# A change to a kernel

A Trainium2 kernel in raw Bass. Each change is traced through the code before it is run; then its result is given, and at the end why.

## The inputs

The reference program's inputs, by name, type and shape:

~~~text
x: float32 [32, 56, 256]
ctx_2048: float32 [32, 1500, 256]
g_xattn: float32 [1]
g_ffn: float32 [1]
L0_xattn_Wq: float32 [256, 256]
L0_xattn_Wk: float32 [256, 256]
L0_xattn_Wv: float32 [256, 256]
L0_ffn_W_gate: float32 [16, 256]
L0_ffn_W_qkv: float32 [768, 256]
~~~

## The kernel

This version passes the check below. Parts that the changes do not touch are left out, as marked.

~~~python
from contextlib import ExitStack
import concourse.bass as bass
from concourse import mybir
F32 = mybir.dt.float32
F32R = mybir.dt.float32r
F16 = mybir.dt.float16
BF16 = mybir.dt.bfloat16
ALU = mybir.AluOpType
ACT = mybir.ActivationFunctionType
AX = mybir.AxisListType
P = 128
B, N, D = 32, 56, 256
M = 1500
H, DH = 32, 8
FH, FD = 16, 16
TILES = 12
MT = M // TILES
PAIRS = B // 2
HALF = 64
IC = D // P
G = 8
TRI = (H + 2) // 3
VW = DH + 1
PAIR_TILES = 2 * TILES
AHEAD_P, AHEAD_T = 3, 5
VB = 6
LN_EPS, RMS_EPS = 1e-5, 1e-6
MASKED = -3.0e38
def gated_attention_kernel(nc, x, ctx_in, g_xattn, g_ffn, wq, wk, wv, w_gate, w_qkv, out):
    with ExitStack() as stack:
        def sb(name, shape, dt=F32):
            return stack.enter_context(nc.sbuf_tensor(name, shape, dt))
        def psum(name, shape):
            return stack.enter_context(nc.psum_tensor(name, shape, F32))
        def sem(name):
            return stack.enter_context(nc.semaphore(name))
        S = psum("S", [P, 4, 512])
        PV = psum("PV", [P, 512])
        Y = psum("Y", [P, 512])
        XC = psum("XC", [P, 512])
        XK = psum("XK", [P, 512])
        x_ctx = XC[:, 0:256].rearrange("p (c m) -> p c m", c=IC)
        x_key = XK[:, 0:256].bitcast(F16).rearrange("p (c m) -> p c m", c=4)
        ident = sb("ident", [P, P])
        ident16 = sb("ident16", [P, P], F16)
# ... lines 46 to 50 left out
        gates = sb("gates", [P, 2])
        tg = sb("tg", [P, 2])
        wn_kv = sb("wn_kv", [P, 2, 2, D])
        wn_q = sb("wn_q", [P, 2, D])
        wn_qkv = sb("wn_qkv", [P, 6, D])
        wn_g = sb("wn_g", [FH, D])
        w_hi = sb("w_hi", [P, IC, 2, H, DH], F32R)
        w_lo = sb("w_lo", [P, IC, 2, H, DH], F32R)
        wq_t = sb("wq_t", [P, IC, D])
        wqkv_t = sb("wqkv_t", [P, IC, 3 * D])
        wg_t = sb("wg_t", [P, IC, FH])
        xs = sb("xs", [P, PAIRS, D])
        q_t = sb("q_t", [P, G, PAIRS + 1, P], F16)
        CH = 4
# ... lines 65 to 69 left out
        nt = sb("nt", [P, CH * H])
        xn = sb("xn", [P, CH, D])
        xn_t = sb("xn_t", [P, CH, IC, P])
        q_sb = sb("q_sb", [P, CH * H, DH])
        q_sq = sb("q_sq", [P, CH * H, DH])
        q_ms = sb("q_ms", [P, CH * H])
        q_ln = sb("q_ln", [P, CH * H])
        q_r = sb("q_r", [P, CH * H])
        q4 = sb("q4", [P, CH, G, 4, 32], F16)
        cx = sb("cx", [P, 2, TILES, D])
        cth = sb("cth", [P, 2, IC, P], F32R)
        ctl = sb("ctl", [P, 2, IC, P], F32R)
        v9 = sb("v9", [P, VB, 33 * VW + 8])
# ... lines 83 to 98 left out
        kt = sb("kt", [P, G, P], F16)
        q_bd = sb("q_bd", [P, 2, G, 4, N], F16)
        prob = sb("prob", [P, 2, H * N])
        pvs = sb("pvs", [P, 504])
        got = sb("got", [P, H * VW])
        rden = sb("rden", [P, H])
        att = sb("att", [P, H, DH])
# ... lines 106 to 123 left out
        vs_bd = sb("vs_bd", [P, 2, 2, 2, FD + 1])
        smax = sb("smax", [P, FH])
        sdif = sb("sdif", [P, FH, N])
        pr = sb("pr", [P, FH, HALF])
        pt = sb("pt", [P, 8, P])
        ry = sb("ry", [P, FH])
        yo = sb("yo", [P, FH, FD])
        s_mem, s_id, s_const, s_ld, s_wt, s_wc, s_tanh = map(sem, (
            "s_mem", "s_id", "s_const", "s_ld", "s_wt", "s_wc", "s_tanh"))
        s_vz = sem("s_vz")
        s_dc = sem("s_dc")
        ln_stat, ln_agg, ln_ve, ln_ln, ln_r0, ln_x = map(sem, (
            "ln_stat", "ln_agg", "ln_ve", "ln_ln", "ln_r0", "ln_x"))
        nw = sem("nw")
        q_tr, q_te, q_mm, q_cp, q_sqd, q_msd, q_lnd, q_r0, q_hat, q_hi, q_lo, q_t4, q_done = map(sem, (
            "q_tr", "q_te", "q_mm", "q_cp", "q_sqd", "q_msd", "q_lnd", "q_r0", "q_hat", "q_hi", "q_lo", "q_t4",
            "q_done"))
        ctx_loaded = [sem("ctx_loaded0"), sem("ctx_loaded1")]
        t1_done, cth_ready, ctl_ready, proj_done, sq_done, ms_done, me_done, kln_done, r0_done = map(sem, (
            "t1_done", "cth_ready", "ctl_ready", "proj_done", "sq_done", "ms_done", "me_done", "kln_done",
# ... lines 144 to 147 left out
        sca_done, scb_done, expa_done, expb_done, qbd_ready = map(sem, (
            "sca_done", "scb_done", "expa_done", "expb_done", "qbd_ready"))
# ... lines 150 to 158 left out
        def ffn_steps(eng, step):
            for u in range(-4, 2):
                step(u, u)
            with eng.Fori(0, (PAIRS - 6) // 2) as i:
                U = eng.snap(i * 2)
                for u in (2, 3):
                    step(u, U + u)
            for u in range(PAIRS - 4, PAIRS):
                step(u, u)
        def is_tile(t):
            return 0 <= t < PAIRS
        def ffn_store(sp):
            with sp.Fori(0, PAIRS) as t:
                sp.wait_ge(f_out, t + 1)
                for j in range(2):
                    sp.dma_start(out[bass.ds(t * 2 + j, 1)].rearrange("o n d -> (o n) d"),
                                 xs[HALF * j:HALF * j + N, bass.ds(t, 1)].rearrange("p o d -> p (o d)")
                                 ).then_inc(f_stored, 16)
            sp.wait_ge(f_stored, 16 * B)
        def ffn_gpsimd(pool):
            def build_k(T):
                pool.wait_ge(f_kst, T + 1)
                nc.gpsimd.tensor_tensor(
                    ks_bd[:], ks_t[:].rearrange("p (j o k) -> p j o k", j=2, o=1)[:, :, :, 0:N]
                    .broadcast_to((P, 2, 8, N)),
                    mask8[:].rearrange("p (j h o) -> p j h o", j=1, o=1).broadcast_to((P, 2, 8, N)), ALU.mult
                ).then_inc(f_ksb, 1)
            with pool.Fori(0, PAIRS) as t:
                build_k(t)
        def norm_estimate(act, which):
            act.wait_ge(ln_ve, which + 1)
            nc.scalar.activation(vln[:, which], ve[:, which], ACT.Ln).then_inc(ln_ln, 1)
            act.wait_ge(ln_ln, which + 1)
            nc.scalar.activation(rst[:, which], vln[:, which], ACT.Exp, scale=-0.5).then_inc(ln_r0, 1)
        def newton_step(dve, y, arg, tmp, base):
            nc.vector.tensor_tensor(tmp, y, y, ALU.mult).then_inc(nw, 1)
            dve.wait_ge(nw, base + 1)
            nc.vector.scalar_tensor_tensor(tmp, tmp, -0.5, arg, ALU.mult, ALU.mult).then_inc(nw, 1)
            dve.wait_ge(nw, base + 2)
            nc.vector.scalar_tensor_tensor(y, tmp, 1.5, y, ALU.add, ALU.mult).then_inc(nw, 1)
            dve.wait_ge(nw, base + 3)
        def layer_norm(dve, which, nw_base):
            for t in range(PAIRS):
                dve.wait_ge(ln_stat, which * PAIRS + t + 1)
                nc.vector.bn_aggr(mv[:, which, t], stats[:, which, t]).then_inc(ln_agg, 1)
            dve.wait_ge(ln_agg, (which + 1) * PAIRS)
            nc.vector.tensor_scalar(ve[:, which], mv[:, which, :, 1], LN_EPS, None, ALU.add).then_inc(ln_ve, 1)
            dve.wait_ge(ln_r0, which + 1)
            newton_step(dve, rst[:, which], ve[:, which], nt[:, 0:PAIRS], nw_base)
        def normed(dst, which, t):
            tile = bass.ds(t, 1)
            return nc.vector.tensor_scalar(
                dst, xs[:, tile].rearrange("p o d -> p (o d)"), mv[:, which, tile, 0], rst[:, which, tile],
                ALU.subtract, ALU.mult)
        def ffn_scalar(act):
            norm_estimate(act, 1)
            def gate_exp(T):
                act.wait_ge(f_gdif, T + 1)
                nc.scalar.activation(gexp[:], gdif[:], ACT.Exp, accum_out=gsum[:]).then_inc(f_gexp, 1)
            def x_out(T):
                act.wait_ge(f_t1, T + 1)
                nc.scalar.copy(xt2[:], x_ctx).then_inc(f_xt, 1)
            def probs_out(T):
                act.wait_ge(f_t3, T + 1)
                nc.scalar.copy(pt[:].rearrange("p (a h) q -> p a (h q)", a=2), S[:, 2:4]).then_inc(f_pt, 1)
            def values(t, T):
                act.wait_ge(f_vs, T + 1)
                for j in range(2):
                    for h in range(2):
                        tail = nc.scalar.copy(vs_bd[HALF * h:HALF * h + HALF, t % 2, j, h, 0:FD],
                                              vsh[HALF * j:HALF * j + HALF, t % 2])
                tail.then_inc(f_vsb, 1)
            def k_out(t, T):
                act.wait_ge(f_t2, T + 1)
                if t > 0:
                    act.wait_ge(f_ksb, T)
                nc.scalar.copy(ks_t[:], XC[:, 256:384]).then_inc(f_kst, 1)
            def score_exp(T):
                act.wait_ge(f_sdif, T + 1)
                nc.scalar.activation(pr[:, :, 0:N], sdif[:], ACT.Exp, scale=FD ** -0.5).then_inc(f_exp, 1)
            def q_out(t, T):
                act.wait_ge(f_q, T + 1)
                nc.scalar.copy(qt2[:, t % 2], XK[:, 0:256].rearrange("p (c m) -> p c m", c=2)).then_inc(f_qt, 1)
            def step(u, U):
                if is_tile(u + 3):
                    x_out(U + 3)
                if is_tile(u):
                    probs_out(U)
                if is_tile(u + 2):
                    k_out(u + 2, U + 2)
                if is_tile(u + 1):
                    values(u + 1, U + 1)
                    score_exp(U + 1)
                if is_tile(u + 3):
                    q_out(u + 3, U + 3)
                    gate_exp(U + 3)
            ffn_steps(act, step)
        def ffn_vector(dve):
            layer_norm(dve, 1, 3 + 3 * CH)
            def row(T):
                return xs[:, bass.ds(T, 1)].rearrange("p o d -> p (o d)")
# ... lines 260 to 289 left out
            def centre(t, T):
                scores = S[:, 0:2, 0:8 * N].rearrange("p c (h k) -> p c h k", h=8)
                dve.wait_ge(f_att, T + 1)
                nc.vector.tensor_reduce(smax[:].rearrange("p (c h) -> p c h", c=2), scores, AX.X, ALU.max
                                        ).then_inc(f_smax, 1)
                dve.wait_ge(f_smax, T + 1)
                if t > 0:
                    dve.wait_ge(f_exp, T)
                nc.vector.tensor_tensor(sdif[:].rearrange("p (c h) k -> p c h k", c=2), scores,
                                        smax[:].rearrange("p (c h o) -> p c h o", c=2, o=1)
                                        .broadcast_to((P, 2, 8, N)), ALU.subtract).then_inc(f_sdif, 1)
            def finish(T):
                got = PV[:, 0:FH * (FD + 1)].rearrange("p (h c) -> p h c", c=FD + 1)
                dve.wait_ge(f_y, T + 1)
                nc.vector.reciprocal(ry[:], got[:, :, FD]).then_inc(f_ry, 1)
                dve.wait_ge(f_ry, T * 2 + 1)
                nc.vector.tensor_tensor(yo[:], got[:, :, 0:FD], ry[:].rearrange("p (h o) -> p h o", o=1)
                                        .broadcast_to((P, FH, FD)), ALU.mult).then_inc(f_ry, 1)
                dve.wait_ge(f_ry, T * 2 + 2)
                nc.vector.tensor_tensor(row(T), row(T), yo[:].rearrange("p h d -> p (h d)"), ALU.add
                                        ).then_inc(f_out, 1)
            def step(u, U):
                if is_tile(u + 1):
                    centre(u + 1, U + 1)
                if is_tile(u + 4):
                    if u + 4 > 0:
                        dve.wait_ge(f_t1, U + 4)
                    normed(xn2[:], 1, U + 4).then_inc(f_xn, 1)
                if is_tile(u + 3):
                    gate(u + 3, U + 3)
                if is_tile(u):
                    finish(U)
# ... lines 322 to 325 left out
            def x_transpose(T):
                pe.wait_ge(f_xn, T + 1)
                for c in range(IC):
                    tail = nc.tensor.transpose(x_ctx[:, c], xn2[:, c * P:c * P + P], ident[:])
                tail.then_inc(f_t1, 1)
# ... lines 331 to 346 left out
            def k_transpose(t, T):
                pe.wait_ge(f_rep, T + 1)
                if t + 1 < PAIRS:
                    pe.wait_ge(f_xt, T + 2)
                nc.tensor.transpose(XC[:, 256:384], ks_rep[:].rearrange("p h d -> p (h d)"), ident[:]
                                    ).then_inc(f_t2, 1)
# ... lines 353 to 368 left out
            def prob_transpose(t, T):
                pe.wait_ge(f_exp, T + 1)
                for h in range(8):
                    tail = nc.tensor.transpose(S[:, 2 + h // 4, (h % 4) * P:(h % 4 + 1) * P],
                                               pr[:, 2 * h:2 * h + 2].rearrange("p a k -> p (a k)"), ident[:])
                tail.then_inc(f_t3, 1)
            def weigh2(t, T):
                pe.wait_ge(f_pt, T + 1)
                pe.wait_ge(f_vsb, T + 1)
                if t > 0:
                    pe.wait_ge(f_out, T)
                for h in range(8):
                    for j in range(2):
                        tail = nc.tensor.matmul(
                            PV[HALF * j:HALF * j + HALF, h * 2 * (FD + 1):(h + 1) * 2 * (FD + 1)],
                            pt[:, h, HALF * j:HALF * j + HALF], vs_bd[:, t % 2, j].rearrange("p h d -> p (h d)"),
                            start=True, stop=True)
                tail.then_inc(f_y, 1)
# ... lines 387 to 398 left out
                    weigh2(u, U)
            ffn_steps(pe, step)
        block = stack.enter_context(nc.Block())
        N_LOADS = 9
        @block.sync
        def _(sp):
            sp.wait_ge(s_mem, 1)
            for j in range(2):
                sp.dma_start(xs[HALF * j:HALF * j + N], x.rearrange("(p j) n d -> j n p d", j=2)[j]).then_inc(s_ld, 16)
            sp.dma_start(wn_q[:], wq.rearrange("(r p) i -> p r i", p=P)).then_inc(s_ld, 16)
            sp.dma_start(wn_kv[:, 0], wk.rearrange("(r p) i -> p r i", p=P)).then_inc(s_ld, 16)
            sp.dma_start(wn_kv[:, 1], wv.rearrange("(r p) i -> p r i", p=P)).then_inc(s_ld, 16)
            sp.dma_start(wn_qkv[:], w_qkv.rearrange("(r p) i -> p r i", p=P)).then_inc(s_ld, 16)
            sp.dma_start(wn_g[:], w_gate).then_inc(s_ld, 16)
            sp.dma_start(gates[:, 0:1], g_xattn.rearrange("(o a) -> o a", o=1).broadcast_to((P, 1))).then_inc(s_ld, 16)
            sp.dma_start(gates[:, 1:2], g_ffn.rearrange("(o a) -> o a", o=1).broadcast_to((P, 1))).then_inc(s_ld, 16)
            rows = ctx_in.rearrange("b (p t) d -> b p t d", t=TILES)
            for b in range(2):
                sp.dma_start(cx[0:MT, b], rows[b]).then_inc(ctx_loaded[b], 16)
            with sp.Fori(0, PAIRS - 1) as pair:
                for b in range(2):
                    sp.wait_ge(t1_done, pair * PAIR_TILES + TILES * (b + 1))
                    sp.dma_start(cx[0:MT, b], rows[bass.ds(pair * 2 + (2 + b), 1)].rearrange("o p t d -> (o p) t d")
                                 ).then_inc(ctx_loaded[b], 16)
            sp.wait_ge(t1_done, B * TILES - TILES)
            sp.dma_start(cx[0:MT, 0], rows[0]).then_inc(ctx_loaded[0], 16)
            ffn_store(sp)
        @block.gpsimd
        def _(pool):
            nc.gpsimd.memset(c_eps[:], RMS_EPS)
            nc.gpsimd.memset(c_half[:], -0.5)
            nc.gpsimd.memset(c_three[:], 1.5)
            nc.gpsimd.memset(ident[:], 0.0).then_inc(s_id, 1)
            pool.wait_ge(s_id, 1)
            nc.gpsimd.affine_select(out=ident[:], in_=ident[:], compare_op=ALU.not_equal, fill=1.0, base=0,
                                    pattern=[[-1, P]], channel_multiplier=1).then_inc(s_id, 1)
            nc.gpsimd.memset(causal[:], 0.0).then_inc(s_id, 1)
            pool.wait_ge(s_id, 3)
            nc.gpsimd.affine_select(out=causal[:], in_=causal[:], compare_op=ALU.is_ge, fill=MASKED, base=0,
                                    pattern=[[1, HALF]], channel_multiplier=-1).then_inc(s_id, 1)
            def build_q(par, pair):
                src = q_t[:, :, bass.ds(pair, 1), HALF * par:HALF * par + N]
                nc.gpsimd.tensor_tensor(
                    q_bd[:, par], src.rearrange("p g o n -> p g o n").broadcast_to((P, G, 4, N)),
                    mask_q[:].rearrange("p (o h) n -> p o h n", o=1).broadcast_to((P, G, 4, N)),
                    ALU.mult).then_inc(qbd_ready, 1)
            def keys_rsqrt(T, k):
                pool.wait_ge(ms_done, T + 1)
                nc.gpsimd.tensor_tensor(kme[:, k % 2], kms[:, k % 2], c_eps[:], ALU.add).then_inc(me_done, 1)
                pool.wait_ge(me_done, T + 1)
                pool.wait_ge(r0_done, T + 1)
                nc.gpsimd.tensor_tensor(kmh[:], kme[:, k % 2], c_half[:], ALU.mult)
                nc.gpsimd.tensor_tensor(kn1[:], kr0[:, k % 2], kr0[:, k % 2], ALU.mult).then_inc(newton, 1)
                pool.wait_ge(newton, T * 4 + 1)
                nc.gpsimd.tensor_tensor(kn2[:], kn1[:], kmh[:], ALU.mult).then_inc(newton, 1)
                pool.wait_ge(newton, T * 4 + 2)
                nc.gpsimd.tensor_tensor(kn3[:], kn2[:], c_three[:], ALU.add).then_inc(newton, 1)
                pool.wait_ge(newton, T * 4 + 3)
                nc.gpsimd.tensor_tensor(kr[:, k % 2], kn3[:], kr0[:, k % 2], ALU.mult).then_inc(newton, 1)
            pool.wait_ge(s_const, 1)
            pool.wait_ge(q_done, CH)
            build_q(0, 0)
            for k in range(AHEAD_P + 1):
                keys_rsqrt(k, k)
            with pool.Fori(0, PAIRS) as pair:
                T0 = pool.snap(pair * PAIR_TILES)
                for k in range(1, PAIR_TILES + 1):
                    keys_rsqrt(T0 + (k + AHEAD_P), k + AHEAD_P)
                    if k % TILES == 2:
                        par = k // TILES
                        build_q(1 - par, pair + par)
            ffn_gpsimd(pool)
        @block.scalar
        def _(act):
            act.wait_ge(s_ld, 16 * N_LOADS)
            nc.scalar.activation(tg[:], gates[:], ACT.Tanh).then_inc(s_tanh, 1)
            nc.scalar.preload_act_table_set("natural_log_exp_and_others")
            act.wait_ge(s_wt, 1)
            nc.scalar.copy(wq_t[:].rearrange("p c (r o) -> p c r o", r=2),
                           S[:, 2].rearrange("p (c r o) -> p c r o", c=IC, r=2)).then_inc(s_wc, 1)
            for n, bank in enumerate((S[:, 3], Y, XK)):
                nc.scalar.copy(wqkv_t[:, :, n * 256:n * 256 + 256].rearrange("p c (r o) -> p c r o", r=2),
                               bank[:].rearrange("p (c r o) -> p c r o", c=IC, r=2)).then_inc(s_wc, 1)
            nc.scalar.copy(wg_t[:], XC[:, 0:IC * FH].rearrange("p (c o) -> p c o", c=IC)).then_inc(s_wc, 1)
            norm_estimate(act, 0)
            with act.Fori(0, CH) as c:
                act.wait_ge(q_tr, c + 1)
                nc.scalar.copy(xn_t[:].rearrange("p (a u) c m -> p a (u c m)", a=2), S[:, 0:2]).then_inc(q_te, 1)
                act.wait_ge(q_mm, c + 1)
                nc.scalar.activation(q_sq[:].rearrange("p (a h) d -> p a (h d)", a=2), S[:, 2:4], ACT.Square,
                                     scale=DH ** -0.5).then_inc(q_sqd, 1)
                nc.scalar.copy(q_sb[:].rearrange("p (a h) d -> p a (h d)", a=2), S[:, 2:4]).then_inc(q_cp, 1)
                act.wait_ge(q_msd, c + 1)
                nc.scalar.activation(q_ln[:], q_ms[:], ACT.Ln).then_inc(q_lnd, 1)
                act.wait_ge(q_lnd, c + 1)
                nc.scalar.activation(q_r[:], q_ln[:], ACT.Exp, scale=-0.5).then_inc(q_r0, 1)
            def drain_projection(T, k):
                act.wait_ge(proj_done, T + 1)
                nc.scalar.copy(v9[:, k % VB, 0:H * VW].rearrange("p (h c) -> p h c", c=VW)[:, :, 0:DH],
                               Y[:, 256:512].rearrange("p (h d) -> p h d", d=DH))
                y_keys = Y[:, 0:256].rearrange("p (h d) -> p h d", d=DH)
                nc.scalar.activation(ksq[:, k % 2], y_keys, ACT.Square, scale=DH ** -0.5).then_inc(sq_done, 1)
                if k >= 2:
                    act.wait_ge(khat_done, T - 1)
                nc.scalar.copy(kc[:, k % 2], y_keys).then_inc(y_free, 1)
            def context_hi(T, k):
                act.wait_ge(t1_done, T + 1)
                nc.scalar.copy(cth[:, k % 2], x_ctx).then_inc(cth_ready, 1)
            def keys_estimate(T, k):
                act.wait_ge(me_done, T + 1)
                nc.scalar.activation(kln[:, k % 2], kme[:, k % 2], ACT.Ln).then_inc(kln_done, 1)
                act.wait_ge(kln_done, T + 1)
                nc.scalar.activation(kr0[:, k % 2], kln[:, k % 2], ACT.Exp, scale=-0.5).then_inc(r0_done, 1)
            def exps(T, k, half, scores, done):
                act.wait_ge(scores, T + 1)
                dst = prob[0:MT, k % 2, half * 896:half * 896 + 896].rearrange("p (a n) -> p a n", a=2)
                nc.scalar.activation(dst, S[0:MT, 2 * half:2 * half + 2, 0:448], ACT.Exp,
                                     scale=DH ** -0.5).then_inc(done, 1)
            act.wait_ge(q_cp, CH)
            nc.scalar.copy(kln[:, 0], q_ln[:, 0:H]).then_inc(expa_done, 1)
            nc.scalar.copy(kln[:, 1], q_ln[:, 0:H]).then_inc(expb_done, 1)
            context_hi(0, 0)
            for k in range(AHEAD_P):
# ... lines 522 to 525 left out
            def act_step(T, k, pair):
                drain_projection(T + 3, k + 3)
                if k and k % TILES == 0:
                    act.wait_ge(pv_done, pair * 2 + k // TILES)
                    nc.scalar.copy(pvs[:], PV[:, 0:504]).then_inc(pvs_ready, 1)
                exps(T, k, 0, sca_done, expa_done)
                context_hi(T + 5, k + 5)
                exps(T, k, 1, scb_done, expb_done)
                keys_estimate(T + 3, k + 3)
                if k and k % TILES == 0:
                    rows = slice(HALF * (k // TILES - 1), HALF * (k // TILES - 1) + N)
                    act.wait_ge(sel_done, pair * 2 + k // TILES)
                    nc.scalar.copy(got[rows], PV[rows, 0:H * VW]).then_inc(pv_free, 1)
            act_step(0, 0, 0)
            with act.Fori(0, PAIRS) as pair:
# ... lines 541 to 543 left out
            ffn_scalar(act)
        @block.vector
        def _(dve):
            nc.vector.memset(xs[:], 0.0)
            nc.vector.memset(cx[96:P], 0.0).then_inc(s_mem, 1)
            nc.vector.memset(v9[:], 1.0)
            nc.vector.memset(q_t[:, :, PAIRS], 0.0)
            nc.vector.memset(pr[:], 0.0)
            nc.vector.memset(vs_bd[:], 0.0).then_inc(s_vz, 1)
            dve.wait_ge(s_vz, 1)
            for h in range(2):
                nc.vector.memset(vs_bd[HALF * h:HALF * h + HALF, :, :, h, FD], 1.0)
            for h in range(FH):
                nc.vector.memset(first[:, h:h + 1], float(FH - h))
            dve.wait_ge(s_id, 4)
            nc.vector.tensor_copy(ident16[:], ident[:])
            nc.vector.tensor_reduce(mask4[:], ident[:].rearrange("p (q h d) -> p h q d", q=4, h=4), AX.XY,
                                    ALU.add).then_inc(s_dc, 1)
            nc.vector.tensor_reduce(mask8[:], ident[:].rearrange("p (h d) -> p h d", h=8), AX.X, ALU.add)
            nc.vector.tensor_copy(spread[:], ident[0:HALF, 0:N].rearrange("p (o k) -> p o k", o=1)
                                  .broadcast_to((HALF, 8, N)))
            dve.wait_ge(s_dc, 1)
            nc.vector.tensor_copy(mask_q[:], mask4[:].rearrange("p (h o) -> p h o", o=1).broadcast_to((P, 4, N))
                                  ).then_inc(s_const, 1)
            dve.wait_ge(s_wt, 1)
            for w in range(2):
                for c in range(IC):
                    for r in range(2):
# ... lines 572 to 575 left out
            for w in range(2):
                for c in range(IC):
                    for r in range(2):
                        src = S[:, w].rearrange("p (c r h d e) -> p c r e h d", c=IC, r=2, h=8, d=DH)[:, c, r]
                        at = w * 16 + r * 8
                        nc.vector.tensor_tensor(w_lo[:, c, :, at:at + 8], src,
                                                w_hi[:, c, :, at:at + 8].bitcast(F32), ALU.subtract
                                                ).then_inc(s_wc, 1)
            dve.wait_ge(s_ld, 16 * N_LOADS)
            for t in range(PAIRS):
                nc.vector.bn_stats(stats[:, 0, t], xs[:, t]).then_inc(ln_stat, 1)
            layer_norm(dve, 0, 0)
            with dve.Fori(0, CH) as c:
                for u in range(CH):
                    normed(xn[:, u], 0, c * CH + u).then_inc(ln_x, 1)
                dve.wait_ge(q_sqd, c + 1)
                nc.vector.tensor_reduce(q_ms[:], q_sq[:], AX.X, ALU.add).then_inc(q_hat, 1)
                dve.wait_ge(q_hat, c * 3 + 1)
                nc.vector.tensor_scalar(q_ms[:], q_ms[:], RMS_EPS, None, ALU.add).then_inc(q_msd, 1)
                dve.wait_ge(q_r0, c + 1)
                newton_step(dve, q_r[:], q_ms[:], nt[:], c * 3 + 3)
                dve.wait_ge(q_cp, c + 1)
                nc.vector.tensor_tensor(q_sb[:], q_sb[:], q_r[:].rearrange("p (h o) -> p h o", o=1)
                                        .broadcast_to((P, CH * H, DH)), ALU.mult).then_inc(q_hat, 1)
                dve.wait_ge(q_hat, c * 3 + 2)
                hat = q_sb[:].rearrange("p (g o h) d -> p g o (h d)", o=1, h=4).broadcast_to((P, CH * G, 2, 32))
                q4v = q4[:].rearrange("p u g a r -> p (u g) a r")
                nc.vector.tensor_copy(q4v[:, :, 0:2], hat).then_inc(q_hat, 1)
                dve.wait_ge(q_hat, c * 3 + 3)
                nc.vector.tensor_tensor(q4v[:, :, 2:4], hat, q4v[:, :, 0:2], ALU.subtract).then_inc(q_lo, 1)
                dve.wait_ge(q_t4, c + 1)
                for u, bank in enumerate((XC, Y, XK, PV)):
                    tail = nc.vector.tensor_copy(q_t[:, :, bass.ds(c * CH + u, 1)].rearrange("p g o m -> p g (o m)"),
                                                 bank[:].bitcast(F16).rearrange("p (g m) -> p g m", g=G))
                tail.then_inc(q_done, 1)
            def context_lo(T, k):
                dve.wait_ge(cth_ready, T + 1)
                nc.vector.tensor_tensor(ctl[:, k % 2], x_ctx, cth[:, k % 2].bitcast(F32), ALU.subtract
                                        ).then_inc(ctl_ready, 1)
            def keys_ms(T, k):
                dve.wait_ge(sq_done, T + 1)
                nc.vector.tensor_reduce(kms[:, k % 2], ksq[:, k % 2], AX.X, ALU.add).then_inc(ms_done, 1)
            def keys_norm(T, k):
                dve.wait_ge(newton, T * 4 + 4)
                nc.vector.tensor_tensor(khat[:], kc[:, k % 2],
                                        kr[:, k % 2].rearrange("p (h o) -> p h o", o=1).broadcast_to((P, H, DH)),
                                        ALU.mult).then_inc(khat_done, 1)
            hat = khat[:].rearrange("p (g h) d -> p g (h d)", h=4)
            def keys_hi(T, k):
                dve.wait_ge(khat_done, T + 1)
                nc.vector.tensor_copy(kp[:, k % 2, :, 0], hat).then_inc(hi_done, 1)
            def keys_lo(T, k):
                dve.wait_ge(hi_done, T + 1)
                nc.vector.tensor_tensor(kp[:, k % 2, :, 1], hat, kp[:, k % 2, :, 0], ALU.subtract
                                        ).then_inc(lo_done, 1)
            def keys_spread(T, k):
                dve.wait_ge(t2_done, T + 1)
                for odd in range(2):
                    for dst in range(2):
                        tail = nc.vector.tensor_copy(
                            kt[HALF * dst:HALF * dst + HALF].rearrange("p (c o) m -> p c o m", o=2)[:, :, odd],
                            x_key[HALF * odd:HALF * odd + HALF])
                tail.then_inc(kt_ready, 1)
# ... lines 639 to 657 left out
            def dve_step(T, k, pair):
                keys_ms(T + 3, k + 3)
                keys_spread(T + 1, k + 1)
                keys_norm(T + 2, k + 2)
                context_lo(T + 5, k + 5)
                keys_hi(T + 2, k + 2)
                keys_lo(T + 2, k + 2)
                if k and k % TILES == 0:
                    normalise(k // TILES - 1, pair)
# ... lines 667 to 685 left out
        @block.tensor
        def _(pe):
            pe.wait_ge(s_id, 4)
            pe.wait_ge(s_ld, 16 * N_LOADS)
            for w in range(2):
                for c in range(IC):
                    for r in range(2):
                        nc.tensor.transpose(S[:, w, (c * 2 + r) * P:(c * 2 + r + 1) * P],
                                            wn_kv[:, w, r, c * P:c * P + P], ident[:])
            for c in range(IC):
                for r in range(2):
                    nc.tensor.transpose(S[:, 2, (c * 2 + r) * P:(c * 2 + r + 1) * P], wn_q[:, r, c * P:c * P + P],
# ... lines 698 to 703 left out
            for c in range(IC):
                tail = nc.tensor.transpose(XC[:, c * FH:c * FH + FH], wn_g[:, c * P:c * P + P], ident[0:FH, 0:FH])
            tail.then_inc(s_wt, 1)
            pe.wait_ge(s_wc, 13)
            with pe.Fori(0, CH) as c:
                pe.wait_ge(ln_x, c * CH + CH)
                for u in range(CH):
                    for k in range(IC):
                        tail = nc.tensor.transpose(S[:, u // 2, ((u % 2) * IC + k) * P:((u % 2) * IC + k + 1) * P],
                                                   xn[:, u, k * P:k * P + P], ident[:])
                tail.then_inc(q_tr, 1)
                pe.wait_ge(q_te, c + 1)
                for u in range(CH):
                    for k in range(IC):
                        tail = nc.tensor.matmul(S[:, 2 + u // 2, (u % 2) * D:(u % 2) * D + D], xn_t[:, u, k],
                                                wq_t[:, k], start=(k == 0), stop=(k == IC - 1))
                tail.then_inc(q_mm, 1)
                pe.wait_ge(q_lo, c + 1)
                for u, bank in enumerate((XC, Y, XK, PV)):
                    for g in range(G):
                        tail = nc.tensor.transpose(bank[:].bitcast(F16)[:, g * P:g * P + P],
                                                   q4[:, u, g].rearrange("p a r -> p (a r)"), ident16[:])
                tail.then_inc(q_t4, 1)
                pe.wait_ge(q_done, c + 1)
            def context_transpose(T, k):
                tile = k % TILES
                for c in range(IC):
                    tail = nc.tensor.transpose(x_ctx[:, c], cx[:, (k // TILES) % 2, tile, c * P:c * P + P], ident[:])
                tail.then_inc(t1_done, 1)
            def project(k):
                steps = [(a, w, c) for a, w in ((cth, w_hi), (cth, w_lo), (ctl, w_hi)) for c in range(IC)]
                for n, (a, w, c) in enumerate(steps):
                    tail = nc.tensor.matmul(Y[:], a[:, k % 2, c], w[:, c].rearrange("p e h d -> p (e h d)"),
                                            start=(n == 0), stop=(n == len(steps) - 1))
                tail.then_inc(proj_done, 1)
            def key_transpose(T, k):
                for c in range(4):
                    tail = nc.tensor.transpose(x_key[:, c], kp[:, k % 2, 2 * c:2 * c + 2].rearrange(
                        "p g a r -> p (g a r)"), ident16[:])
                tail.then_inc(t2_done, 1)
            def score(par, half, done):
                for g in range(4 * half, 4 * half + 4):
                    tail = nc.tensor.matmul(S[:, g // 2, (g % 2) * 4 * N:(g % 2 + 1) * 4 * N], kt[:, g],
                                            q_bd[:, par, g].rearrange("p h n -> p (h n)"), start=True, stop=True)
                tail.then_inc(done, 1)
# ... lines 749 to 760 left out
            def select(par):
                for slot in range(3):
                    for a in range(3):
                        dst = PV[HALF * par:HALF * par + N, 0:36 * VW].rearrange("p (s i a c) -> p s a i c", s=3, i=4,
                                                                                a=3)[:, slot, a]
                        tail = nc.tensor.matmul(
                            dst, pvs[:, slot * 3 * N + a * N:slot * 3 * N + a * N + N],
                            ident[:].rearrange("p (i r) -> p i r", r=32)[:, :, a * VW:a * VW + VW],
                            start=True, stop=True)
                tail.then_inc(sel_done, 1)
            pe.wait_ge(ctx_loaded[0], 16)
            context_transpose(0, 0)
            for k in range(AHEAD_P):
                pe.wait_ge(ctl_ready, k + 1)
# ... lines 775 to 816 left out
_INS = ["x", "ctx_2048", "g_xattn", "g_ffn", "L0_xattn_Wq", "L0_xattn_Wk", "L0_xattn_Wv", "L0_ffn_W_gate",
        "L0_ffn_W_qkv"]
def kernel(**inputs):
# ... lines 820 to 825 left out
    for name in _INS:
        a = _np.ascontiguousarray(inputs[name])
        arrays[f"in_{name}_dram"] = a
        args.append(nc.dram_tensor(f"in_{name}_dram", a.shape, _mybir.dt.from_np(a.dtype), kind="ExternalInput").ap())
    args.append(nc.dram_tensor("out_0_dram", (B, N, D), _mybir.dt.float32, kind="ExternalOutput").ap())
# ... lines 831 to 834 left out
~~~

## The check

Each version is built for the chip and then run in the instruction-level simulator with its race detector on. The run must end, and the outputs must be finite and agree with the reference within bounds. A version can fail by a data race, a semaphore race, a deadlock, NaN or inf, wrong values, a read of memory that it has not written, or a refusal by the build. The simulator fills memory that was never written with NaN and refuses most reads of bytes that still belong to an earlier tile. The race detector takes semaphore waits and drains, with what follows from them, as order. Queue order serves between TensorE's matmuls and transposes, except in the row-tile case below; on another engine it does not order a compute instruction's write after an earlier compute instruction's read, whatever the distance. It also counts as data races, when nothing orders them, two engines on one PSUM bank and 32-partition quadrant, reads included; two matmuls from different row tiles of one tiling mode into one bank and quadrant; and two Pool instructions in which different Q7 cores both read or both write the same 16 partitions, the cores being counted from each operand's start partition. A wait on an engine's compute instruction covers its earlier compute instructions. Most reads of SBUF or PSUM bytes last written under another tensor's name are refused, padding included.

## Change 1, to the kernel above

~~~diff
--- before.py
+++ after.py
@@ -70,12 +70,11 @@
         nt = sb("nt", [P, CH * H])
         xn = sb("xn", [P, CH, D])
         xn_t = sb("xn_t", [P, CH, IC, P])
-        q_sb = sb("q_sb", [P, CH * H, DH])
-        q_sq = sb("q_sq", [P, CH * H, DH])
+        q_sb = sb("q_sb", [P, 2, CH * H, DH])
         q_ms = sb("q_ms", [P, CH * H])
         q_ln = sb("q_ln", [P, CH * H])
         q_r = sb("q_r", [P, CH * H])
-        q4 = sb("q4", [P, CH, G, 4, 32], F16)
+        q4 = sb("q4", [P, CH * G, 4, 32], F16)
         cx = sb("cx", [P, 2, TILES, D])
         cth = sb("cth", [P, 2, IC, P], F32R)
         ctl = sb("ctl", [P, 2, IC, P], F32R)
@@ -99,6 +98,7 @@
         kt = sb("kt", [P, G, P], F16)
         q_bd = sb("q_bd", [P, 2, G, 4, N], F16)
         prob = sb("prob", [P, 2, H * N])
+        q_sq = prob[:, 0, 0:CH * H * DH].rearrange("p (h d) -> p h d", d=DH)
         pvs = sb("pvs", [P, 504])
         got = sb("got", [P, H * VW])
         rden = sb("rden", [P, H])
@@ -128,16 +128,16 @@
         pt = sb("pt", [P, 8, P])
         ry = sb("ry", [P, FH])
         yo = sb("yo", [P, FH, FD])
-        s_mem, s_id, s_const, s_ld, s_wt, s_wc, s_tanh = map(sem, (
-            "s_mem", "s_id", "s_const", "s_ld", "s_wt", "s_wc", "s_tanh"))
-        s_vz = sem("s_vz")
+        ld_kv, ld_w, ld_gates, ld_x, ld_pad = map(sem, ("ld_kv", "ld_w", "ld_gates", "ld_x", "ld_pad"))
+        s_fill, s_id, s_const, s_wkv, s_wt, s_wc, s_tanh = map(sem, (
+            "s_fill", "s_id", "s_const", "s_wkv", "s_wt", "s_wc", "s_tanh"))
         s_dc = sem("s_dc")
         ln_stat, ln_agg, ln_ve, ln_ln, ln_r0, ln_x = map(sem, (
             "ln_stat", "ln_agg", "ln_ve", "ln_ln", "ln_r0", "ln_x"))
         nw = sem("nw")
-        q_tr, q_te, q_mm, q_cp, q_sqd, q_msd, q_lnd, q_r0, q_hat, q_hi, q_lo, q_t4, q_done = map(sem, (
-            "q_tr", "q_te", "q_mm", "q_cp", "q_sqd", "q_msd", "q_lnd", "q_r0", "q_hat", "q_hi", "q_lo", "q_t4",
-            "q_done"))
+        q_tr, q_te, q_mm, q_cp, q_sqd, q_msd, q_lnd, q_r0, q_red, q_hat, q_hi, q_lo1, q_lo, q_t4, q_done = map(sem, (
+            "q_tr", "q_te", "q_mm", "q_cp", "q_sqd", "q_msd", "q_lnd", "q_r0", "q_red", "q_hat", "q_hi", "q_lo1", "q_lo",
+            "q_t4", "q_done"))
         ctx_loaded = [sem("ctx_loaded0"), sem("ctx_loaded1")]
         t1_done, cth_ready, ctl_ready, proj_done, sq_done, ms_done, me_done, kln_done, r0_done = map(sem, (
             "t1_done", "cth_ready", "ctl_ready", "proj_done", "sq_done", "ms_done", "me_done", "kln_done",
@@ -399,21 +399,24 @@
                     weigh2(u, U)
             ffn_steps(pe, step)
         block = stack.enter_context(nc.Block())
-        N_LOADS = 9
         @block.sync
         def _(sp):
-            sp.wait_ge(s_mem, 1)
+            sp.dma_start(wn_kv[:, 0], wk.rearrange("(r p) i -> p r i", p=P)).then_inc(ld_kv, 16)
+            sp.dma_start(wn_kv[:, 1], wv.rearrange("(r p) i -> p r i", p=P)).then_inc(ld_kv, 16)
+            sp.dma_start(wn_q[:], wq.rearrange("(r p) i -> p r i", p=P)).then_inc(ld_w, 16)
+            sp.dma_start(wn_qkv[:], w_qkv.rearrange("(r p) i -> p r i", p=P)).then_inc(ld_w, 16)
+            sp.dma_start(wn_g[:], w_gate).then_inc(ld_w, 16)
+            sp.dma_start(gates[:, 0:1], g_xattn.rearrange("(o a) -> o a", o=1).broadcast_to((P, 1))
+                         ).then_inc(ld_gates, 16)
+            sp.dma_start(gates[:, 1:2], g_ffn.rearrange("(o a) -> o a", o=1).broadcast_to((P, 1))
+                         ).then_inc(ld_gates, 16)
             for j in range(2):
-                sp.dma_start(xs[HALF * j:HALF * j + N], x.rearrange("(p j) n d -> j n p d", j=2)[j]).then_inc(s_ld, 16)
-            sp.dma_start(wn_q[:], wq.rearrange("(r p) i -> p r i", p=P)).then_inc(s_ld, 16)
-            sp.dma_start(wn_kv[:, 0], wk.rearrange("(r p) i -> p r i", p=P)).then_inc(s_ld, 16)
-            sp.dma_start(wn_kv[:, 1], wv.rearrange("(r p) i -> p r i", p=P)).then_inc(s_ld, 16)
-            sp.dma_start(wn_qkv[:], w_qkv.rearrange("(r p) i -> p r i", p=P)).then_inc(s_ld, 16)
-            sp.dma_start(wn_g[:], w_gate).then_inc(s_ld, 16)
-            sp.dma_start(gates[:, 0:1], g_xattn.rearrange("(o a) -> o a", o=1).broadcast_to((P, 1))).then_inc(s_ld, 16)
-            sp.dma_start(gates[:, 1:2], g_ffn.rearrange("(o a) -> o a", o=1).broadcast_to((P, 1))).then_inc(s_ld, 16)
+                batch = x.rearrange("(p j) n d -> j n p d", j=2)[j]
+                sp.dma_start(xs[HALF * j:HALF * j + N], batch).then_inc(ld_x, 16)
+                sp.dma_start(xs[HALF * j + N:HALF * j + HALF], batch[0:HALF - N]).then_inc(ld_x, 16)
             rows = ctx_in.rearrange("b (p t) d -> b p t d", t=TILES)
             for b in range(2):
+                sp.dma_start(cx[MT:P, b], rows[b, 0:P - MT]).then_inc(ld_pad, 16)
                 sp.dma_start(cx[0:MT, b], rows[b]).then_inc(ctx_loaded[b], 16)
             with sp.Fori(0, PAIRS - 1) as pair:
                 for b in range(2):
@@ -436,6 +439,14 @@
             pool.wait_ge(s_id, 3)
             nc.gpsimd.affine_select(out=causal[:], in_=causal[:], compare_op=ALU.is_ge, fill=MASKED, base=0,
                                     pattern=[[1, HALF]], channel_multiplier=-1).then_inc(s_id, 1)
+            nc.gpsimd.memset(v9[:], 1.0)
+            nc.gpsimd.memset(q_t[:, :, PAIRS], 0.0)
+            nc.gpsimd.memset(pr[:], 0.0)
+            nc.gpsimd.memset(vs_bd[:], 0.0).then_inc(s_fill, 1)
+            pool.wait_ge(s_fill, 1)
+            for h in range(2):
+                tail = nc.gpsimd.memset(vs_bd[HALF * h:HALF * h + HALF, :, :, h, FD], 1.0)
+            tail.then_inc(s_fill, 1)
             def build_q(par, pair):
                 src = q_t[:, :, bass.ds(pair, 1), HALF * par:HALF * par + N]
                 nc.gpsimd.tensor_tensor(
@@ -455,6 +466,7 @@
                 nc.gpsimd.tensor_tensor(kn3[:], kn2[:], c_three[:], ALU.add).then_inc(newton, 1)
                 pool.wait_ge(newton, T * 4 + 3)
                 nc.gpsimd.tensor_tensor(kr[:, k % 2], kn3[:], kr0[:, k % 2], ALU.mult).then_inc(newton, 1)
+            pool.wait_ge(s_fill, 2)
             pool.wait_ge(s_const, 1)
             pool.wait_ge(q_done, CH)
             build_q(0, 0)
@@ -470,7 +482,7 @@
             ffn_gpsimd(pool)
         @block.scalar
         def _(act):
-            act.wait_ge(s_ld, 16 * N_LOADS)
+            act.wait_ge(ld_gates, 32)
             nc.scalar.activation(tg[:], gates[:], ACT.Tanh).then_inc(s_tanh, 1)
             nc.scalar.preload_act_table_set("natural_log_exp_and_others")
             act.wait_ge(s_wt, 1)
@@ -481,17 +493,29 @@
                                bank[:].rearrange("p (c r o) -> p c r o", c=IC, r=2)).then_inc(s_wc, 1)
             nc.scalar.copy(wg_t[:], XC[:, 0:IC * FH].rearrange("p (c o) -> p c o", c=IC)).then_inc(s_wc, 1)
             norm_estimate(act, 0)
-            with act.Fori(0, CH) as c:
-                act.wait_ge(q_tr, c + 1)
-                nc.scalar.copy(xn_t[:].rearrange("p (a u) c m -> p a (u c m)", a=2), S[:, 0:2]).then_inc(q_te, 1)
-                act.wait_ge(q_mm, c + 1)
-                nc.scalar.activation(q_sq[:].rearrange("p (a h) d -> p a (h d)", a=2), S[:, 2:4], ACT.Square,
-                                     scale=DH ** -0.5).then_inc(q_sqd, 1)
-                nc.scalar.copy(q_sb[:].rearrange("p (a h) d -> p a (h d)", a=2), S[:, 2:4]).then_inc(q_cp, 1)
-                act.wait_ge(q_msd, c + 1)
-                nc.scalar.activation(q_ln[:], q_ms[:], ACT.Ln).then_inc(q_lnd, 1)
-                act.wait_ge(q_lnd, c + 1)
-                nc.scalar.activation(q_r[:], q_ln[:], ACT.Exp, scale=-0.5).then_inc(q_r0, 1)
+            for c in range(CH + 1):
+                if c < CH:
+                    act.wait_ge(q_tr, c + 1)
+                    nc.scalar.copy(xn_t[:].rearrange("p (a u) c m -> p a (u c m)", a=2), S[:, 0:2]).then_inc(q_te, 1)
+                if c > 0:
+                    act.wait_ge(q_msd, c)
+                    nc.scalar.activation(q_ln[:], q_ms[:], ACT.Ln).then_inc(q_lnd, 1)
+                    act.wait_ge(q_lnd, c)
+                    nc.scalar.activation(q_r[:], q_ln[:], ACT.Exp, scale=-0.5).then_inc(q_r0, 1)
+                if c < CH:
+                    act.wait_ge(q_mm, c + 1)
+                    if c > 0:
+                        act.wait_ge(q_red, c)
+                    nc.scalar.activation(q_sq.rearrange("p (a h) d -> p a (h d)", a=2), S[:, 2:4], ACT.Square,
+                                         scale=DH ** -0.5).then_inc(q_sqd, 1)
+                    nc.scalar.copy(q_sb[:, c % 2].rearrange("p (a h) d -> p a (h d)", a=2), S[:, 2:4]
+                                   ).then_inc(q_cp, 1)
+                if c > 0:
+                    act.wait_ge(q_t4, c)
+                    for u, bank in enumerate((XC, Y, XK, PV)):
+                        tail = nc.scalar.copy(q_t[:, :, (c - 1) * CH + u],
+                                              bank[:].bitcast(F16).rearrange("p (g m) -> p g m", g=G))
+                    tail.then_inc(q_done, 1)
             def drain_projection(T, k):
                 act.wait_ge(proj_done, T + 1)
                 nc.scalar.copy(v9[:, k % VB, 0:H * VW].rearrange("p (h c) -> p h c", c=VW)[:, :, 0:DH],
@@ -514,7 +538,7 @@
                 dst = prob[0:MT, k % 2, half * 896:half * 896 + 896].rearrange("p (a n) -> p a n", a=2)
                 nc.scalar.activation(dst, S[0:MT, 2 * half:2 * half + 2, 0:448], ACT.Exp,
                                      scale=DH ** -0.5).then_inc(done, 1)
-            act.wait_ge(q_cp, CH)
+            act.wait_ge(s_fill, 2)
             nc.scalar.copy(kln[:, 0], q_ln[:, 0:H]).then_inc(expa_done, 1)
             nc.scalar.copy(kln[:, 1], q_ln[:, 0:H]).then_inc(expb_done, 1)
             context_hi(0, 0)
@@ -544,15 +568,6 @@
             ffn_scalar(act)
         @block.vector
         def _(dve):
-            nc.vector.memset(xs[:], 0.0)
-            nc.vector.memset(cx[96:P], 0.0).then_inc(s_mem, 1)
-            nc.vector.memset(v9[:], 1.0)
-            nc.vector.memset(q_t[:, :, PAIRS], 0.0)
-            nc.vector.memset(pr[:], 0.0)
-            nc.vector.memset(vs_bd[:], 0.0).then_inc(s_vz, 1)
-            dve.wait_ge(s_vz, 1)
-            for h in range(2):
-                nc.vector.memset(vs_bd[HALF * h:HALF * h + HALF, :, :, h, FD], 1.0)
             for h in range(FH):
                 nc.vector.memset(first[:, h:h + 1], float(FH - h))
             dve.wait_ge(s_id, 4)
@@ -565,7 +580,7 @@
             dve.wait_ge(s_dc, 1)
             nc.vector.tensor_copy(mask_q[:], mask4[:].rearrange("p (h o) -> p h o", o=1).broadcast_to((P, 4, N))
                                   ).then_inc(s_const, 1)
-            dve.wait_ge(s_wt, 1)
+            dve.wait_ge(s_wkv, 1)
             for w in range(2):
                 for c in range(IC):
                     for r in range(2):
@@ -581,33 +596,37 @@
                         nc.vector.tensor_tensor(w_lo[:, c, :, at:at + 8], src,
                                                 w_hi[:, c, :, at:at + 8].bitcast(F32), ALU.subtract
                                                 ).then_inc(s_wc, 1)
-            dve.wait_ge(s_ld, 16 * N_LOADS)
+            dve.wait_ge(ld_x, 64)
             for t in range(PAIRS):
                 nc.vector.bn_stats(stats[:, 0, t], xs[:, t]).then_inc(ln_stat, 1)
             layer_norm(dve, 0, 0)
-            with dve.Fori(0, CH) as c:
-                for u in range(CH):
-                    normed(xn[:, u], 0, c * CH + u).then_inc(ln_x, 1)
-                dve.wait_ge(q_sqd, c + 1)
-                nc.vector.tensor_reduce(q_ms[:], q_sq[:], AX.X, ALU.add).then_inc(q_hat, 1)
-                dve.wait_ge(q_hat, c * 3 + 1)
-                nc.vector.tensor_scalar(q_ms[:], q_ms[:], RMS_EPS, None, ALU.add).then_inc(q_msd, 1)
-                dve.wait_ge(q_r0, c + 1)
-                newton_step(dve, q_r[:], q_ms[:], nt[:], c * 3 + 3)
-                dve.wait_ge(q_cp, c + 1)
-                nc.vector.tensor_tensor(q_sb[:], q_sb[:], q_r[:].rearrange("p (h o) -> p h o", o=1)
-                                        .broadcast_to((P, CH * H, DH)), ALU.mult).then_inc(q_hat, 1)
-                dve.wait_ge(q_hat, c * 3 + 2)
-                hat = q_sb[:].rearrange("p (g o h) d -> p g o (h d)", o=1, h=4).broadcast_to((P, CH * G, 2, 32))
-                q4v = q4[:].rearrange("p u g a r -> p (u g) a r")
-                nc.vector.tensor_copy(q4v[:, :, 0:2], hat).then_inc(q_hat, 1)
-                dve.wait_ge(q_hat, c * 3 + 3)
-                nc.vector.tensor_tensor(q4v[:, :, 2:4], hat, q4v[:, :, 0:2], ALU.subtract).then_inc(q_lo, 1)
-                dve.wait_ge(q_t4, c + 1)
-                for u, bank in enumerate((XC, Y, XK, PV)):
-                    tail = nc.vector.tensor_copy(q_t[:, :, bass.ds(c * CH + u, 1)].rearrange("p g o m -> p g (o m)"),
-                                                 bank[:].bitcast(F16).rearrange("p (g m) -> p g m", g=G))
-                tail.then_inc(q_done, 1)
+            for c in range(CH + 1):
+                if c < CH:
+                    if c > 0:
+                        dve.wait_ge(q_tr, c)
+                    for u in range(CH):
+                        tail = normed(xn[:, u], 0, c * CH + u)
+                    tail.then_inc(ln_x, 1)
+                if c > 0:
+                    dve.wait_ge(q_sqd, c)
+                    nc.vector.tensor_reduce(q_ms[:], q_sq, AX.X, ALU.add).then_inc(q_red, 1)
+                    dve.wait_ge(q_red, c)
+                    nc.vector.tensor_scalar(q_ms[:], q_ms[:], RMS_EPS, None, ALU.add).then_inc(q_msd, 1)
+                    dve.wait_ge(q_r0, c)
+                    newton_step(dve, q_r[:], q_ms[:], nt[:], c * 3)
+                    dve.wait_ge(q_cp, c)
+                    q = q_sb[:, (c - 1) % 2]
+                    nc.vector.tensor_tensor(q, q, q_r[:].rearrange("p (h o) -> p h o", o=1)
+                                            .broadcast_to((P, CH * H, DH)), ALU.mult).then_inc(q_hat, 1)
+                    dve.wait_ge(q_hat, c)
+                    if c > 1:
+                        dve.wait_ge(q_t4, c - 1)
+                    hat = q.rearrange("p (g o h) d -> p g o (h d)", o=1, h=4)
+                    nc.vector.tensor_copy(q4[:, :, 0:2], hat.broadcast_to((P, CH * G, 2, 32))).then_inc(q_hi, 1)
+                    dve.wait_ge(q_hi, c)
+                    nc.vector.tensor_tensor(q4[:, :, 2:3], hat, q4[:, :, 0:1], ALU.subtract).then_inc(q_lo1, 1)
+                    dve.wait_ge(q_lo1, c)
+                    nc.vector.tensor_copy(q4[:, :, 3], q4[:, :, 2]).then_inc(q_lo, 1)
             def context_lo(T, k):
                 dve.wait_ge(cth_ready, T + 1)
                 nc.vector.tensor_tensor(ctl[:, k % 2], x_ctx, cth[:, k % 2].bitcast(F32), ALU.subtract
@@ -686,12 +705,14 @@
         @block.tensor
         def _(pe):
             pe.wait_ge(s_id, 4)
-            pe.wait_ge(s_ld, 16 * N_LOADS)
+            pe.wait_ge(ld_kv, 32)
             for w in range(2):
                 for c in range(IC):
                     for r in range(2):
-                        nc.tensor.transpose(S[:, w, (c * 2 + r) * P:(c * 2 + r + 1) * P],
-                                            wn_kv[:, w, r, c * P:c * P + P], ident[:])
+                        tail = nc.tensor.transpose(S[:, w, (c * 2 + r) * P:(c * 2 + r + 1) * P],
+                                                   wn_kv[:, w, r, c * P:c * P + P], ident[:])
+            tail.then_inc(s_wkv, 1)
+            pe.wait_ge(ld_w, 48)
             for c in range(IC):
                 for r in range(2):
                     nc.tensor.transpose(S[:, 2, (c * 2 + r) * P:(c * 2 + r + 1) * P], wn_q[:, r, c * P:c * P + P],
@@ -705,26 +726,33 @@
                 tail = nc.tensor.transpose(XC[:, c * FH:c * FH + FH], wn_g[:, c * P:c * P + P], ident[0:FH, 0:FH])
             tail.then_inc(s_wt, 1)
             pe.wait_ge(s_wc, 13)
-            with pe.Fori(0, CH) as c:
-                pe.wait_ge(ln_x, c * CH + CH)
-                for u in range(CH):
-                    for k in range(IC):
-                        tail = nc.tensor.transpose(S[:, u // 2, ((u % 2) * IC + k) * P:((u % 2) * IC + k + 1) * P],
-                                                   xn[:, u, k * P:k * P + P], ident[:])
-                tail.then_inc(q_tr, 1)
-                pe.wait_ge(q_te, c + 1)
-                for u in range(CH):
-                    for k in range(IC):
-                        tail = nc.tensor.matmul(S[:, 2 + u // 2, (u % 2) * D:(u % 2) * D + D], xn_t[:, u, k],
-                                                wq_t[:, k], start=(k == 0), stop=(k == IC - 1))
-                tail.then_inc(q_mm, 1)
-                pe.wait_ge(q_lo, c + 1)
-                for u, bank in enumerate((XC, Y, XK, PV)):
-                    for g in range(G):
-                        tail = nc.tensor.transpose(bank[:].bitcast(F16)[:, g * P:g * P + P],
-                                                   q4[:, u, g].rearrange("p a r -> p (a r)"), ident16[:])
-                tail.then_inc(q_t4, 1)
-                pe.wait_ge(q_done, c + 1)
+            for c in range(CH + 1):
+                if c < CH:
+                    pe.wait_ge(ln_x, c + 1)
+                    for u in range(CH):
+                        for k in range(IC):
+                            tail = nc.tensor.transpose(
+                                S[:, u // 2, ((u % 2) * IC + k) * P:((u % 2) * IC + k + 1) * P],
+                                xn[:, u, k * P:k * P + P], ident[:])
+                    tail.then_inc(q_tr, 1)
+                    pe.wait_ge(q_te, c + 1)
+                    if c > 0:
+                        pe.wait_ge(q_cp, c)
+                    for u in range(CH):
+                        for k in range(IC):
+                            tail = nc.tensor.matmul(S[:, 2 + u // 2, (u % 2) * D:(u % 2) * D + D], xn_t[:, u, k],
+                                                    wq_t[:, k], start=(k == 0), stop=(k == IC - 1))
+                    tail.then_inc(q_mm, 1)
+                if c > 0:
+                    pe.wait_ge(q_lo, c)
+                    if c > 1:
+                        pe.wait_ge(q_done, c - 1)
+                    for u, bank in enumerate((XC, Y, XK, PV)):
+                        for g in range(G):
+                            tail = nc.tensor.transpose(bank[:].bitcast(F16)[:, g * P:g * P + P],
+                                                       q4[:, u * G + g].rearrange("p a r -> p (a r)"), ident16[:])
+                    tail.then_inc(q_t4, 1)
+            pe.wait_ge(q_done, CH)
             def context_transpose(T, k):
                 tile = k % TILES
                 for c in range(IC):
@@ -768,6 +796,7 @@
                             ident[:].rearrange("p (i r) -> p i r", r=32)[:, :, a * VW:a * VW + VW],
                             start=True, stop=True)
                 tail.then_inc(sel_done, 1)
+            pe.wait_ge(ld_pad, 32)
             pe.wait_ge(ctx_loaded[0], 16)
             context_transpose(0, 0)
             for k in range(AHEAD_P):
~~~

### Trace

1. The hunks, in order.
- `q_sb` gains two slots; `q4` becomes `[P, 32, 4, 32]`.
- `q_sq` becomes a view of `prob[:, 0, 0:1024]`.
- `s_mem`, `s_ld` and `s_vz` go; `ld_kv`, `ld_w`, `ld_gates`, `ld_x`, `ld_pad`, `s_fill`, `s_wkv`, `q_red` and `q_lo1` come.
- SP: loads are regrouped; the pad rows of `xs` and `cx` are filled by DMA.
- Pool: takes the memsets of `v9`, `q_t[:, :, PAIRS]`, `pr` and `vs_bd`; waits `s_fill` 2.
- ScalarE: waits `ld_gates`; five-trip query loop, now draining XC, Y, XK and PV; `s_fill` 2 replaces `q_cp` 4.
- VectorE: memsets removed; waits `s_wkv` and `ld_x`; five-trip loop.
- TensorE: waits `ld_kv`, `ld_w` and `ld_pad`; five-trip loop; final `q_done` 4.

2. Load counts. The Trainium skill, "DMA: Bandwidth & Descriptors", states that only the full increment means the data landed, and that a partial count on a shared semaphore can pass early. `ld_kv` has 2 DMAs and a wait for 32. `ld_w` has 3 and 48. `ld_gates` has 2 and 32. `ld_x` has 4 and 64. `ld_pad` has 2 and 32. Every wait asks for the whole total.

3. Pad rows. `batch` is `[56, 16, 256]`, so `batch[0:8]` fills `xs[56:64]` and `xs[120:128]`; with rows 0:56 and 64:120 all 128 partitions are written before `bn_stats`. `MT` is 125, and `rows[b, 0:3]` fills `cx[125:128, b]` before `context_transpose(0, 0)`. The reloads touch only `cx[0:MT]`. Can non-zero pads reach the output? `build_q` and `build_k` take `0:N`, and `exps` takes `0:MT`. `values` copies 64 rows, but `pr[:, :, 56:64]` stays 0.0 because `score_exp` writes `0:N`, so finite pad values get zero weight. `ffn_store` sends 56 rows per half.

4. Early start of VectorE. After `s_wkv` 1 it reads `S[:, 0]` and `S[:, 1]`, while TensorE writes `S[:, 2]` and XC in the printed lines. The Trainium skill, "PSUM — Partial Sum Buffer", makes a collision a matter of one bank and quadrant; each `S[:, w]` is 512 fp32, a bank of its own. TensorE returns to `S[:, 0:2]` only after `s_wc` 13, which is 5 ScalarE copies plus 8 `w_lo` subtractions. Lines 572 to 575 and 698 to 703 are left out.

5. Pool memsets. Do different Q7 cores write the same partitions unordered? The four full memsets start at partition 0, as does `causal[:]`, so core k keeps partitions 16k onward. The `h = 1` memset starts at 64, so its core 0 writes 64 to 79, which core 4 wrote earlier. The Trainium skill, "GPSIMD Engine Reference", warns that consecutive Pool instructions are no barrier between cores. `pool.wait_ge(s_fill, 1)` stands before it and `pool.wait_ge(s_fill, 2)` after it. The `h = 0` and `h = 1` memsets cover disjoint halves. All operands are in SBUF. ScalarE waits `s_fill` 2 before it writes `v9`, `pr` or `vs_bd`, and TensorE's `f_exp` and `f_vsb` waits inherit that order.

6. Does the query loop make progress?
- Trip 0: `ln_x` 1, `q_tr` 1, `q_te` 1, `q_mm` 1, `q_sqd` 1, `q_cp` 1.
- Trip 1: VectorE meets `q_tr` 1 and gives `ln_x` 2, `q_red` 1, `q_msd` 1. TensorE gives `q_tr` 2. ScalarE gives `q_te` 2, `q_r0` 1. TensorE gives `q_mm` 2. VectorE gives `q_lo` 1, then follow `q_t4` 1 and `q_done` 1.
- Trip 2 adds waits for `q_t4` 1 and `q_done` 1, both raised in trip 1.
- Trip 4 runs only the `c > 0` parts and ends with `q_t4` 4 and `q_done` 4.
No wait points forward. The Newton bases are 3, 6, 9 and 12, so `nw` ends at 15, which equals `3 + 3 * CH` in `ffn_vector`.

7. PSUM reuse in the loop. `S[:, 0:2]` is rewritten in trip c after TensorE waited `q_te` c in trip c-1. `S[:, 2:4]` is rewritten after `q_cp` c, whose copy covers the earlier Square. XC, Y, XK and PV are first written in trip 1, behind `s_wc` 13, and later behind `q_done` c-1. ScalarE reads them behind `q_t4` c. The fp16 view is 1024 elements, 8 × 128, which matches `q_t[:, :, (c - 1) * CH + u]`, indices 0 to 15. After the loop `pe.wait_ge(q_done, CH)` guards the XC write of `context_transpose`.

8. SBUF reuse in the loop.
- `xn`: rewritten behind `q_tr` c.
- `xn_t`: ScalarE waited `q_mm` c in trip c-1.
- `q_sq`: rewritten behind `q_red` c.
- `q_sb[:, 0]`: rewritten in ScalarE trip 2, last read by the subtraction in VectorE trip 1. `act.wait_ge(q_red, 2)` names a VectorE instruction of trip 2, which covers it. Slot 1 in trip 3 falls under `q_red` 3.
- `q_ms`: the reduce of trip c+1 follows `q_r0` c, which covers the Ln read, and the `nw` waits cover the Newton read.
- `q_ln` and `q_r`: ScalarE rewrites them behind `q_msd` c+1, raised after VectorE waited `q_r0` c and issued its multiply.
- `q4`: `q_t4` c-1 covers TensorE's reads and, through `q_lo` c-1, VectorE's own read of `q4[:, :, 2]`. Inside a trip `q_hat`, `q_hi` and `q_lo1` separate each write from its read.

9. Values of `q4`. Slots 0 and 1 hold the fp16 copy of `hat`. Slot 2 is `hat` minus slot 0, and slot 3 is its copy, equal to the former broadcast subtraction. `hat` is `[P, 32, 1, 32]` against `q4[:, :, 2:3]` of the same shape, and `q4[:, u * G + g]` addresses the old `[u, g]`.

10. The alias on `prob`. The view takes 1024 of 1792 elements and carries the same tensor name. Can the first `exps` overwrite it while the last reduce reads? ScalarE trip 4 waits `q_msd` 4, raised after `dve.wait_ge(q_red, 4)`. That chain also passes through `q_sqd` 4, so the last Square is covered. The space is unchanged: 4 KiB gained on `q_sb`, 4 KiB freed by `q_sq`.

11. The dropped `act.wait_ge(q_cp, CH)`. The two `kln` copies read `q_ln`, written before `act.wait_ge(q_lnd, 4)`. They raise `expa_done` and `expb_done` as ScalarE instructions later than the last `S[:, 2:4]` read, so a wait on them covers that read. The TensorE waits before `score` are in the left-out `pe_step`. `build_q(0, 0)` still waits `q_done` 4, now raised by ScalarE.

12. Weighing. No printed line leaves a race, a short count, a cycle or an unwritten read. The riskiest new access is the ScalarE rewrite of `q_sb[:, c % 2]` against VectorE's reads one trip earlier, closed by `act.wait_ge(q_red, c)`. Next comes the offset Pool memset, closed by the two `s_fill` waits. The remaining doubt lies in the left-out lines of `gate` and `normalise`, which see the new pad values, in those of `weigh`, and in lines 572 to 575. The version is expected to pass.

Verdict before the run: it passes the check (chance of passing: 80 in 100).

### Result

The version passed the check.

## Why change 1 passed

A near version failed with a data race:

~~~text
RaceCondition: Serialization hazard (Pool instruction with Q7 core 0 writing SBUF partitions 64-79 then Pool instruction with Q7 core 4 writing SBUF partitions 64-79): the earlier instruction is Pool instruction #18 and engine Pool is only synchronized with Pool instructions through #16 when the current instruction issues; two Q7 cores both reading, or both writing, the same 16 SBUF partitions at the same time can corrupt data and hang the Pool engine (seen on trn2 hardware). Make the Pool engine wait for the earlier instruction's completion before it issues the current one.
Earlier instruction:
[cut]
~~~

From that version to this one:

~~~diff
--- before.py
+++ after.py
@@ -467,4 +467,5 @@
                 pool.wait_ge(newton, T * 4 + 3)
                 nc.gpsimd.tensor_tensor(kr[:, k % 2], kn3[:], kr0[:, k % 2], ALU.mult).then_inc(newton, 1)
+            pool.wait_ge(s_fill, 2)
             pool.wait_ge(s_const, 1)
             pool.wait_ge(q_done, CH)
~~~

The weakest place is Pool's `memset(vs_bd[HALF * h:HALF * h + HALF, :, :, h, FD], 1.0)` for `h = 1`, which starts at partition 64. The rule comes from the check and the message: Q7 cores are counted from the operand's start partition, and two different cores may not write the same 16 partitions unordered, whatever the tensor. Here core 0 writes 64-79. The next Pool write, `q_bd[:, par]` in `build_q(0, 0)`, starts at 0, so core 4 writes 64-79.

`pool.wait_ge(s_fill, 2)` orders the two, and `pool.wait_ge(s_fill, 1)` guards the other side. The near version lacks only the former wait. There #18 is likely the `h = 1` memset, #16 the `vs_bd[:]` memset that raises `s_fill` 1, and the later instruction `build_q`. The waits on `s_const` and `q_done` do not cover #18, because VectorE, which raises `s_const`, never waits for `s_fill`, and ScalarE waits for `s_fill` 2 only after it raises `q_done` 4. Before the change these memsets ran on VectorE.

The message reports corruption and hangs on trn2. A chip run of either version: not run.

The trace in hindsight. Step 5 decided it: it found core 0 against core 4 on partitions 64 to 79 and quoted both `s_fill` waits.

Step 5 did not name `build_q` as the write that follows. Step 12 ranked this hazard second, behind `q_sb[:, c % 2]`, and no run shows what dropping `act.wait_ge(q_red, c)` does.

Steps 3, 4 and 11 rested partly on left-out lines (`weigh`, `gate`, `normalise`, the `w_hi` copies, `pe_step`). The pass settles those doubts in the simulator only: the non-zero pad rows left the outputs within bounds, and the early start on `s_wkv` raised no bank conflict.

To carry over. When a change moves onto Pool a write whose operand starts at a non-zero partition, compare its core-to-partition mapping with the Pool writes before and after it, in any tensor. Where different cores write the same partitions, confirm that a wait on completion or an explicit drain stands between the two writes.
